# A change to a kernel

A Trainium2 kernel in raw Bass. Each change is traced through the code before it is run; then its result is given, and at the end why.

## The inputs

From the reference program:

~~~python
kernel_name = 'mk_metaformer_d1_conv_nchw2048_r4_f9501d'
_drawn_inputs = setup_inputs
def setup_inputs(seed: int=0):
    np.random.seed(seed)
    _w = jnp.asarray
    def _rec_inputs():
        import jax
        import jax.numpy as jnp
        _gk = jax.random.key(seed)
        x = -0.0003929 + 0.9999 * jax.random.normal(jax.random.fold_in(_gk, 1), (4, 512, 16, 32), jnp.float32)
        return x
    x = _rec_inputs()
    def _L0_conv_setup():
        import jax, jax.numpy as jnp
        import numpy as np
        B, L, H, D = (4, 512, 16, 32)
        KERNEL_SIZES = (3, 7, 15)
        C = H * D
        def _causal_dwconv(x_flat, w):
            k = w.shape[-1]
            return jax.lax.conv_general_dilated(x_flat, w, window_strides=(1,), padding=[(k - 1, 0)], dimension_numbers=('NCH', 'OIH', 'NCH'), feature_group_count=x_flat.shape[1])
        key = jax.random.key(seed)
        k0, k1, k2, k3, k4 = jax.random.split(key, 5)
        x = jax.random.normal(k0, (B, L, H, D), dtype=jnp.float32)
        w3 = jax.random.normal(k1, (C, 1, 3), dtype=jnp.float32) * 0.02
        w7 = jax.random.normal(k2, (C, 1, 7), dtype=jnp.float32) * 0.02
        w15 = jax.random.normal(k3, (C, 1, 15), dtype=jnp.float32) * 0.02
        bound = 1.0 / np.sqrt(3 * D)
        w_mix = jax.random.uniform(k4, (D, 3 * D), dtype=jnp.float32, minval=-bound, maxval=bound)
        return {'x': x, 'w3': w3, 'w7': w7, 'w15': w15, 'w_mix': w_mix}
    _L0_conv_all = _L0_conv_setup()
    _L0_conv_in = {k: v for k, v in _L0_conv_all.items() if k in ('w3', 'w7', 'w15', 'w_mix')}
    del _L0_conv_all
    def _L0_ffn_setup():
        import jax, jax.numpy as jnp
        import numpy as np
        NUM_EXPERTS = 8
        TOP_K = 2
        FFN_DIM = 512
        HIDDEN_DIM = 1024
        key = jax.random.key(seed)
        k0, k1, k2, k3, k4 = jax.random.split(key, 5)
        scale = 0.02
        return {'hidden_states': jax.random.normal(k0, (2, 256, FFN_DIM), dtype=jnp.float32), 'gate_w': jax.random.normal(k1, (NUM_EXPERTS, FFN_DIM), dtype=jnp.float32) * scale, 'w1': jax.random.normal(k2, (NUM_EXPERTS, FFN_DIM, HIDDEN_DIM), dtype=jnp.float32) * scale, 'w2': jax.random.normal(k3, (NUM_EXPERTS, HIDDEN_DIM, FFN_DIM), dtype=jnp.float32) * scale, 'w3': jax.random.normal(k4, (NUM_EXPERTS, FFN_DIM, HIDDEN_DIM), dtype=jnp.float32) * scale}
    _L0_ffn_all = _L0_ffn_setup()
    _L0_ffn_in = {k: v for k, v in _L0_ffn_all.items() if k in ('gate_w', 'w1', 'w2', 'w3')}
    del _L0_ffn_all
    return {'x': x, 'L0_conv_w3': _L0_conv_in['w3'], 'L0_conv_w7': _L0_conv_in['w7'], 'L0_conv_w15': _L0_conv_in['w15'], 'L0_conv_w_mix': _L0_conv_in['w_mix'], 'L0_ffn_gate_w': _L0_ffn_in['gate_w'], 'L0_ffn_w1': _L0_ffn_in['w1'], 'L0_ffn_w2': _L0_ffn_in['w2'], 'L0_ffn_w3': _L0_ffn_in['w3']}
def setup_inputs(seed=0):
    import zlib
    import numpy as np
    out = dict(_drawn_inputs(seed))
    spreads = {}
    factors = {'L0_conv_w3': 4.47, 'L0_conv_w7': 3.127}
    for name, (base, spread) in spreads.items():
        noise = np.random.default_rng([zlib.crc32(name.encode()), seed]).standard_normal(out[name].shape)
        drawn = base * np.exp(spread * noise) if base else spread * noise
        out[name] = jnp.asarray(drawn.astype(out[name].dtype))
    for name, factor in factors.items():
        out[name] = (out[name] * factor).astype(out[name].dtype)
    return out
~~~

## The kernel

This version passes the check below. Parts that the changes do not touch are left out, as marked.

~~~python
from contextlib import ExitStack
import concourse.bass as bass
from concourse import mybir
F32 = mybir.dt.float32
F32R = mybir.dt.float32r
I32 = mybir.dt.int32
ALU = mybir.AluOpType
ACT = mybir.ActivationFunctionType
AX_X = mybir.AxisListType.X
P = 128
NB = 4
L = 512
C = 512
NQ = L // P
D = 32
NBLK = C // D
TAPS = (3, 7, 15)
NS = len(TAPS)
LAGS = tuple(NQ * -(-(k + NQ - 1) // NQ) for k in TAPS)
PAD = max(LAGS) // NQ - 1
NG = C // P
NT = NB * NG
E = 8
# ... lines 24 to 31 stand in the diff
    taps_dram = (w3c, w7c, w15c)
    x_nat = x.rearrange("b (i q) h w -> b i q (h w)", q=NQ)
    out_nat = out.rearrange("b (i q) h w -> b i q (h w)", q=NQ)
    def raw_src(e, k):
        if k < 4:
            w = (w1, w3)[k % 2]
            cols = slice(512 * (k // 2), 512 * (k // 2) + 512)
            return w[bass.ds(e, 1), :, cols].rearrange("e (i q) n -> i (e q) n", q=NQ)
        rows = slice(512 * (k - 4), 512 * (k - 4) + 512)
        return w2[bass.ds(e, 1), rows, :].rearrange("e (c p) n -> p (e c) n", p=P)
    with ExitStack() as ctx:
        def sb(name, shape, dt=F32, c=ctx):
# ... lines 44 to 52 stand in the diff
        iota = sb("iota", [P, P])
# ... lines 54 to 65 stand in the diff
            mixw = sb("mixw", [D, NS * D], c=s)
            gatew = sb("gatew", [E, L], c=s)
            mix4 = sb("mix4", [D, NS, NQ, D], c=s)
            mixT = sb("mixT", [P, NS, D], c=s)
            same = sb("same", [P, P], c=s)
# ... lines 71 to 98 stand in the diff
            hT_lo = sb("hT_lo", [P, 2, 4, P], F32R, c=s)
            xg = sb("xg", [P, NQ, P], c=s)
# ... lines 101 to 107 stand in the diff
        st6 = sb("st6", [P, 6])
        mv = sb("mv", [P, 2])
        rstd_t = sb("rstd_t", [P, 1])
        B = [ctx.enter_context(nc.psum_tensor(f"bank{n}", [P, 512], F32)) for n in range(8)]
        x_in = [sem(f"x_in{b}") for b in range(NB)]
        x_blocks = sem("x_blocks")
        taps_in, small_in = sem("taps_in"), sem("small_in")
        taps_zeroed, consts = sem("taps_zeroed"), sem("consts")
        pool_step, dve_step = sem("pool_step"), sem("dve_step")
        mix4_ready, small_ps, small_out = sem("mix4_ready"), sem("small_ps"), sem("small_out")
        xt_ps0, xs_out, pads = sem("xt_ps0"), sem("xs_out"), sem("pads")
        mom_ready, mom_ps = sem("mom_ready"), sem("mom_ps")
        var_in, sd_out = sem("var_in"), sem("sd_out")
        xs_norm, wc_ready = sem("xs_norm"), sem("wc_ready")
        conv_ps, conv_out = sem("conv_ps"), sem("conv_out")
# ... lines 123 to 128 stand in the diff
        routed = sem("routed")
        raw_in = [sem(f"raw_in{k}") for k in range(UNITS)]
        hi_ready, lo_ready = sem("hi_ready"), sem("lo_ready")
        xg_in, xg_ps, xT_hi_out, xT_lo_out = sem("xg_in"), sem("xg_ps"), sem("xT_hi_out"), sem("xT_lo_out")
        unit_done = sem("unit_done")
# ... lines 134 to 143 stand in the diff
        def tokens(n):
            g, b = gb(n)
            return X[:, b, 4 * g:4 * g + 4, :, :].rearrange("p k q d -> p (k q d)")
# ... lines 147 to 160 stand in the diff
        def _(sp):
            for b in range(NB):
                if b >= 2:
                    sp.wait_ge(x_blocks, b - 1)
# ... lines 165 to 195 stand in the diff
        def _(pool):
            steps = [0]
            def then_next(ins):
                steps[0] += 1
                ins.then_inc(pool_step, 1)
                pool.wait_ge(pool_step, steps[0])
            for n in range(NS):
                pool.memset(taps[n][:], 0.0).then_inc(taps_zeroed, 1)
            pool.memset(xs[:, :, :, 0:PAD], 0.0).then_inc(pads, 1)
            then_next(pool.memset(ident[:], 0.0))
            pool.affine_select(out=ident[:], in_=ident[:], compare_op=ALU.not_equal, fill=1.0, base=0,
                               pattern=[[-1, P]], channel_multiplier=1).then_inc(consts, 1)
            then_next(pool.memset(same[:], 0.0))
            for a in range(NQ):
                v = same[:].rearrange("p (q m) -> p q m", q=NQ)
                then_next(pool.affine_select(out=v, in_=v, compare_op=ALU.not_equal, fill=1.0 / NQ,
                                             base=-D * a, pattern=[[0, NQ], [-1, D]], channel_multiplier=1))
            pool.memset(ones[:], 1.0).then_inc(consts, 1)
            pool.wait_ge(consts, 2)
            pool.affine_select(out=below[:], in_=ones[:], compare_op=ALU.is_gt, fill=0.0, base=0,
                               pattern=[[1, P]], channel_multiplier=-1).then_inc(consts, 1)
            pool.wait_ge(taps_in, 16 * NQ * NS)
            pool.wait_ge(small_out, 2)
            for n, v in enumerate(LAGS):
                for j in range(NS):
                    b0 = (j - n) % NS
                    nb = len(range(b0, NBLK, NS))
                    pool.tensor_tensor(
                        wc[n][:, b0::NS, :, :],
                        taps[n][:, b0::NS, ::-1].unsqueeze(3).broadcast_to([P, nb, v, D]),
                        mixT[:, j, :].unsqueeze(1).unsqueeze(1).broadcast_to([P, nb, v, D]),
                        ALU.mult).then_inc(wc_ready, 1)
            flat = dict(allow_small_or_imprecise_dtypes=True)
# ... lines 229 to 256 stand in the diff
            act.dma_start(gatew[:], gate_w).then_inc(small_in, 16)
            act.wait_ge(taps_zeroed, NS)
            for n, k in enumerate(TAPS):
                src = taps_dram[n].rearrange("(blk m) o k -> m blk (o k)", m=D)
                for p in range(NQ):
                    at = LAGS[n] - k - p
                    act.dma_start(taps[n][D * p:D * p + D, :, at:at + k], src).then_inc(taps_in, 16)
# ... lines 264 to 266 left out
            for n in range(NB * 4):
                b, k4 = n // 4, n % 4
                act.wait_ge(xt_ps0, n + 1)
                act.activation(xs[:, 4 * k4:4 * k4 + 4, b, PAD:], B[n % 4][:].rearrange("p (k i) -> p k i", i=P),
                               ACT.Copy).then_inc(xs_out, 1)
                if b >= 1 and k4 == 3:
                    deviation(b - 1)
            deviation(NB - 1)
            for i in range(STEPS):
                if i < NBLK:
                    act.wait_ge(conv_ps, i + 1)
                    if i >= 8:
                        act.wait_ge(ct_ps, 4 * (i // 4 - 1))
                    act.activation(cs[:, i % 8, :, :], B[i % 2][:].rearrange("p (b i) -> p b i", i=P),
                                   ACT.Copy).then_inc(conv_out, 1)
                n = i - 5
# ... lines 283 to 288 stand in the diff
                if 0 <= n < NT:
                    act.wait_ge(xn_ready, n + 1)
                    act.dma_start(xn_dram[P * col(n):P * col(n) + P, :],
                                  xnb[:, n % 2, :, :].rearrange("p q i -> p (q i)")).then_inc(xn_st[n % 2], 16)
                    act.wait_ge(xnT_ps, n + 1)
# ... lines 294 to 350 stand in the diff
            pe.wait_ge(consts, 1)
            pe.wait_ge(mix4_ready, 1)
            for j in range(NS):
                pe.transpose(B[5][:, D * j:D * j + D], mix4[:, j, :, :].rearrange("d q m -> d (q m)"), ident[0:D, 0:D])
            for q in range(NQ):
                ins = pe.transpose(B[5][:, P + E * q:P + E * q + E], gatew[:, q::NQ], ident[0:E, 0:E])
            ins.then_inc(small_ps, 1)
            def moments(b, k):
                pe.wait_ge(mom_ready, 2 * b + k + 1)
                pe.matmul(B[4 + k][:, NBLK * b:NBLK * b + NBLK], same[:], mom[:, (0, 4)[k], :],
# ... lines 361 to 363 left out
            for b in range(NB):
                pe.wait_ge(x_blocks, b + 1)
                for k4 in range(4):
# ... lines 367 to 369 left out
                    for k in range(4):
                        ins = pe.transpose(B[n % 4][:, P * k:P * k + P],
                                           X[:, b, 4 * k4 + k, :, :].rearrange("p q d -> p (q d)"), ident[:])
                    ins.then_inc(xt_ps0, 1)
# ... lines 374 to 378 left out
            def conv(i):
# ... lines 380 to 386 left out
                for a, (n, blk, d) in enumerate(parts):
                    ins = pe.matmul(B[i % 2][:].rearrange("p (b i) -> p b i", i=P),
# ... lines 389 to 391 left out
                ins.then_inc(conv_ps, 1)
            pe.wait_ge(xs_norm, NB)
            pe.wait_ge(pads, 1)
            for i in range(STEPS):
# ... lines 396 to 398 left out
                if 0 <= n < NT:
# ... lines 400 to 403 left out
                    for k in range(4):
                        ins = pe.transpose(B[2 + n % 2][:, P * k:P * k + P], cs[:, (4 * g + k) % 8, b, :], ident[:])
                    ins.then_inc(ct_ps, 1)
                n = i - 5
                if 0 <= n < NT:
                    g, b = gb(n)
                    pe.wait_ge(resid, n + 1)
                    if n >= 2:
                        pe.wait_ge(tok_out, n - 1)
                    for q in range(NQ):
                        ins = pe.transpose(B[4 + n % 2][:, P * q:P * q + P], xc[:, n % 2, q, :], ident[:])
                    ins.then_inc(tok_ps, 1)
                n = i - 6
                if 0 <= n < NT:
# ... lines 418 to 420 left out
                    for q in range(NQ):
                        ins = pe.transpose(B[6][:, P * q:P * q + P], xnb[:, n % 2, q, :], ident[:])
                    ins.then_inc(xnT_ps, 1)
                n = i - 7
                if 0 <= n < NT:
                    pe.wait_ge(xnT_out, n + 1)
                    for q in range(NQ):
                        ins = pe.matmul(B[7][:, E * col(n):E * col(n) + E], xnT[:, q, :], gateT[:, q, :],
                                        start=(q == 0), stop=(q == NQ - 1))
                    ins.then_inc(logit_ps, 1)
            pe.wait_ge(mask_ready, 1)
            pe.wait_ge(consts, CONSTS)
            masks = RT[6][:].rearrange("p t e -> p (t e)")
            pe.matmul(B[0][:, 0:P], below[:], masks, start=True, stop=True)
# ... lines 435 to 441 stand in the diff
                pe.wait_ge(xg_in, n * 16)
# ... lines 443 to 481 stand in the diff
                up(2)
# ... lines 483 to 513 stand in the diff
            def then_next(ins):
                steps[0] += 1
                ins.then_inc(dve_step, 1)
                dve.wait_ge(dve_step, steps[0])
            dve.wait_ge(small_in, 32)
            dve.tensor_copy(mix4[:], mixw[:].rearrange("d (j m) -> d j m", j=NS).unsqueeze(2)
                            .broadcast_to([D, NS, NQ, D])).then_inc(mix4_ready, 1)
            dve.wait_ge(small_ps, 1)
            dve.tensor_copy(mixT[:], B[5][:, 0:NS * D].rearrange("p (j d) -> p j d", d=D)).then_inc(small_out, 1)
            dve.tensor_copy(gateT[:], B[5][:, P:P + NQ * E].rearrange("p (q e) -> p q e", e=E)).then_inc(small_out, 1)
# ... lines 524 to 529 left out
            for b in range(NB):
                if b + 1 < NB:
                    to_blocks(b + 1)
                for k in range(NBLK):
                    if k % 4 == 0:
                        dve.wait_ge(xs_out, 4 * b + k // 4 + 1)
                    ins = dve.bn_stats(bn6[:, k, :], xs[:, k, b, PAD:])
# ... lines 537 to 539 left out
                dve.tensor_scalar(mean, mean, 0.5, None, ALU.mult).then_inc(mom_ready, 1)
# ... lines 541 to 547 left out
                dve.scalar_tensor_tensor(out=mom[:, 4, :], in0=var, scalar=1.0 / P, in1=dev,
                                         op0=ALU.mult, op1=ALU.add).then_inc(mom_ready, 1)
                dve.wait_ge(mom_ps, 2 * b + 2)
                dve.tensor_scalar(dev, B[5][:, NBLK * b:NBLK * b + NBLK], EPS_C, None, ALU.add).then_inc(var_in, 1)
                dve.wait_ge(sd_out, b + 1)
                then_next(dve.reciprocal(dev, dev))
                for k in range(NBLK):
                    ins = dve.tensor_scalar(xs[:, k, b, PAD:], xs[:, k, b, PAD:], mean_all[:, k:k + 1],
                                            dev[:, k:k + 1], ALU.subtract, ALU.mult)
                ins.then_inc(xs_norm, 1)
            for i in range(STEPS):
                n = i - 4
                if 0 <= n < NT:
# ... lines 561 to 564 left out
                    dve.tensor_tensor(xc[:, n % 2, :, :].rearrange("p q (k d) -> p k q d", d=D),
                                      B[2 + n % 2][:].rearrange("p (k q d) -> p k q d", q=NQ, d=D),
                                      X[:, b, 4 * g:4 * g + 4, :, :], ALU.add).then_inc(resid, 1)
                n = i - 5
                if 0 <= n < NT:
                    dve.wait_ge(tok_out, n + 1)
                    then_next(dve.bn_stats(st6[:], tokens(n)))
                    then_next(dve.bn_aggr(mv[:], st6[:]))
                    dve.tensor_scalar(rstd_t[:], mv[:, 1:2], EPS_T, None, ALU.add).then_inc(var_in, 1)
                    dve.wait_ge(sd_out, NB + n + 1)
                    then_next(dve.reciprocal(rstd_t[:], rstd_t[:]))
                    if n >= 2:
                        dve.wait_ge(xn_st[n % 2], 16 * (n // 2))
                        dve.wait_ge(xnT_ps, n - 1)
                    dve.tensor_scalar(xnb[:, n % 2, :, :].rearrange("p q i -> p (q i)"), tokens(n), mv[:, 0:1], rstd_t[:],
                                      ALU.subtract, ALU.mult).then_inc(xn_ready, 1)
            lg, ex, p, m1, m2, rest, both, before, base, sel = (RT[k][:] for k in range(10))
            scan = (RT[10][:], RT[11][:])
            def wide(v):
                return v.unsqueeze(2).broadcast_to([P, NT, E])
            ranks = rank8[:].unsqueeze(1).broadcast_to([P, NT, E])
            top, total, rsum, p1, p2, psum2, pick = (small[:, k, :] for k in range(7))
# ... lines 587 to 592 stand in the diff
            dve.tensor_tensor(ex, lg, wide(top), ALU.subtract).then_inc(ex_in, 1)
            def pick_first(values, biggest, mask):
                then_next(dve.tensor_tensor(sel, values, wide(biggest), ALU.is_equal))
                then_next(dve.tensor_tensor(sel, sel, ranks, ALU.mult))
                then_next(dve.tensor_reduce(pick, sel, AX_X, ALU.max))
                then_next(dve.tensor_tensor(mask, ranks, wide(pick), ALU.is_equal))
            pick_first(lg, top, m1)
            then_next(dve.scalar_tensor_tensor(out=rest, in0=m1, scalar=-3.0e38, in1=lg, op0=ALU.mult, op1=ALU.add))
            then_next(dve.tensor_reduce(top, rest, AX_X, ALU.max))
            pick_first(rest, top, m2)
            dve.tensor_tensor(both, m1, m2, ALU.add).then_inc(mask_ready, 1)
            dve.wait_ge(ex_out, 1)
            then_next(dve.tensor_reduce(total, ex, AX_X, ALU.add))
# ... lines 606 to 626 left out
            then_next(dve.tensor_tensor(over, cnt.unsqueeze(2).broadcast_to([P, E, 16]),
                                        thresholds[:].unsqueeze(1).broadcast_to([P, E, 16]), ALU.is_gt))
            then_next(dve.tensor_reduce(ntile, over, AX_X, ALU.add))
            then_next(dve.tensor_scalar(ntile, ntile, 1.0, None, ALU.max))
            then_next(dve.tensor_copy(end, ntile))
            for e in range(1, E):
                then_next(dve.tensor_tensor(end[:, e:e + 1], end[:, e:e + 1], end[:, e - 1:e], ALU.add))
            then_next(dve.tensor_tensor(start_t, end, ntile, ALU.subtract))
            then_next(dve.tensor_tensor(before, B[0][:, 0:NT * E].rearrange("p (t e) -> p t e", e=E), scan[a], ALU.add))
            then_next(dve.scalar_tensor_tensor(out=base, in0=start_t.unsqueeze(1).broadcast_to([P, NT, E]),
                                               scalar=float(P), in1=before, op0=ALU.mult, op1=ALU.add))
            for j, mask in enumerate((m1, m2)):
# ... lines 639 to 677 stand in the diff
                        for k in ks:
# ... lines 679 to 717 stand in the diff
    import numpy as _np
    import concourse.bacc as _bacc
    from concourse import mybir as _mybir
    from concourse.bass_utils import run_bass_kernel_spmd as _run
    nc = _bacc.Bacc("TRN2", target_bir_lowering=False, num_devices=1)
    arrays, args = {}, []
    for name in _INS:
        a = _np.ascontiguousarray(inputs[name])
        arrays[f"in_{name}"] = a
        args.append(nc.dram_tensor(f"in_{name}", a.shape, _mybir.dt.from_np(a.dtype), kind="ExternalInput").ap())
    args.append(nc.dram_tensor("out_x", inputs["x"].shape, F32, kind="ExternalOutput").ap())
# ... lines 729 to 731 left out
~~~

## The check

Each version is built for the chip and then run in the instruction-level simulator with its race detector on. The run must end, and the outputs must be finite and agree with the reference within bounds. A version can fail by a data race, a semaphore race, a deadlock, NaN or inf, wrong values, a read of memory that it has not written, or a refusal by the build. The simulator fills memory that was never written with NaN and refuses most reads of bytes that still belong to an earlier tile.

## Change 1, to the kernel above

~~~diff
--- before.py
+++ after.py
@@ -24,8 +24,9 @@
 HID = 1024
 TILES = NT * 2 + E - 1
 SLOT_TILES = TILES + 1
+POOL_UNITS = 5
 UNITS = 6
-RING = 9
+TOKENS = NT * P
 EPS_C = 1e-6
 EPS_T = 1e-5
 def metaformer(nc, x, w3c, w7c, w15c, w_mix, gate_w, w1, w2, w3, out):
@@ -44,9 +45,8 @@
             return c.enter_context(nc.sbuf_tensor(name, shape, dt))
         def sem(name):
             return ctx.enter_context(nc.semaphore(name))
-        xn_dram = nc.dram_tensor("xn_rows", [NT * P, L], F32, kind="Internal").ap()
-        y_dram = nc.dram_tensor("expert_rows", [TILES * P, L], F32, kind="Internal").ap()
-        X = sb("X", [P, NB, NBLK, NQ, D])
+        xn_dram = nc.dram_tensor("xn_rows", [TOKENS, L], F32, kind="Internal").ap()
+        acc_dram = nc.dram_tensor("acc_rows", [TOKENS + P, L], F32, kind="Internal").ap()
         ident = sb("ident", [P, P])
         below = sb("below", [P, P])
         ones = sb("ones", [P, P])
@@ -54,12 +54,28 @@
         thresholds = sb("thresholds", [P, 16])
         rank8 = sb("rank8", [P, E])
         tokid = sb("tokid", [P, NT])
+        spare = sb("spare", [P, SLOT_TILES])
         gates = sb("gates", [P, 2, NT])
-        slot_i = sb("slot_i", [P, 2, NT], I32)
         src_i = sb("src_i", [P, SLOT_TILES], I32)
-        tile_expert = sb("tile_expert", [1, SLOT_TILES], I32)
+        dst_i = sb("dst_i", [P, SLOT_TILES], I32)
+        slot_gate = sb("slot_gate", [P, SLOT_TILES])
+        gather_at = sb("gather_at", [P, 1], I32)
+        add_at = sb("add_at", [P, 1], I32)
+        tile_units = sb("tile_units", [1, TILES], I32)
         tile_last = sb("tile_last", [1, TILES], I32)
-        release = sb("release", [1, E, UNITS], I32)
+        with ExitStack() as s:
+            X = sb("X", [P, NB, NBLK, NQ, D], c=s)
+        with ExitStack() as s:
+            RT = [sb(f"rt{n}", [P, NT, E], c=s) for n in range(12)]
+            small = sb("small", [P, 10, 16], c=s)
+            cmp = sb("cmp", [P, SLOT_TILES * E], c=s)
+            sl_i = sb("sl_i", [P, 2, 2 * NT], I32, c=s)
+            sl_f = sb("sl_f", [P, 2, 2 * NT], c=s)
+            ohr = sb("ohr", [P, 2, P], c=s)
+        with ExitStack() as s:
+            sb("held0", [P, 2048 * 2], c=s)
+            oht = sb("oht", [P, 2 * NT, 2, SLOT_TILES], c=s)
+        sb("held1", [P, NB * NBLK * P])
         with ExitStack() as s:
             xin = sb("xin", [P, 2, NQ, C], c=s)
             taps = [sb(f"taps{n}", [P, NBLK, v], c=s) for n, v in enumerate(LAGS)]
@@ -71,28 +87,18 @@
             wc = [sb(f"wc{n}", [P, NBLK, v, D], c=s) for n, v in enumerate(LAGS)]
             xs = sb("xs", [P, NBLK, NB, PAD + P], c=s)
         with ExitStack() as s:
-            w_lo = sb("w_lo", [P, RING, 4, 512], F32R, c=s)
-            w_hi = sb("w_hi", [P, RING, 4, 512], F32R, c=s)
+            w_raw = sb("w_raw", [P, UNITS, 4, 512], c=s)
+            w_lo = sb("w_lo", [P, UNITS, 4, 512], F32R, c=s)
+            w_hi = sb("w_hi", [P, UNITS, 4, 512], F32R, c=s)
         with ExitStack() as s:
-            w_raw = sb("w_raw", [P, RING, 4, 512], c=s)
-        with ExitStack() as s:
-            yb = sb("yb", [P, 4, 2, L], c=s)
-            res = sb("res", [P, 2, NQ, P], c=s)
+            rows = sb("rows", [P, 2, NG, L], c=s)
             ot = sb("ot", [P, 2, NQ, C], c=s)
-        sb("held", [P, RING * 4 * 512 * 2])
+        sb("held2", [P, 3 * UNITS * 4 * 512])
         with ExitStack() as s:
             cs = sb("cs", [P, 8, NB, P], c=s)
             xnb = sb("xnb", [P, 2, NQ, P], c=s)
             xnT = sb("xnT", [P, NQ, P], c=s)
             xc = sb("xc", [P, 2, NQ, P], c=s)
-        with ExitStack() as s:
-            RT = [sb(f"rt{n}", [P, NT, E], c=s) for n in range(12)]
-            small = sb("small", [P, 10, 16], c=s)
-            cmp = sb("cmp", [P, SLOT_TILES * E], c=s)
-            ohr = sb("ohr", [P, 2, P], c=s)
-            oht = sb("oht", [P, 2, SLOT_TILES], c=s)
-            sl_i = sb("sl_i", [P, 2, 2 * NT], I32, c=s)
-            sl_f = sb("sl_f", [P, 2, 2 * NT], c=s)
         with ExitStack() as s:
             h = sb("h", [P, 2, 512], c=s)
             hT_hi = sb("hT_hi", [P, 2, 4, P], F32R, c=s)
@@ -101,7 +107,7 @@
             xT_hi = sb("xT_hi", [P, NQ, P], F32R, c=s)
             xT_lo = sb("xT_lo", [P, NQ, P], F32R, c=s)
             y = sb("y", [P, L], c=s)
-        sb("held2", [P, 26 * 256])
+        sb("held3", [P, 26 * 256])
         gateT = sb("gateT", [P, NQ, E])
         bn6 = sb("bn6", [P, NBLK, 6])
         mom = sb("mom", [P, 6, NBLK])
@@ -123,6 +129,9 @@
         ct_ps, resid = sem("ct_ps"), sem("resid")
         tok_ps, tok_out, xn_ready = sem("tok_ps"), sem("tok_out"), sem("xn_ready")
         xn_st = [sem("xn_st0"), sem("xn_st1")]
+        acc_st = [sem("acc_st0"), sem("acc_st1")]
+        spare_st = sem("spare_st")
+        gather_index, add_index = sem("gather_index"), sem("add_index")
         xnT_ps, xnT_out, logit_ps = sem("xnT_ps"), sem("xnT_out"), sem("logit_ps")
         ex_in, ex_out = sem("ex_in"), sem("ex_out")
         mask_ready, count_ps, onehot, src_ps = sem("mask_ready"), sem("count_ps"), sem("onehot"), sem("src_ps")
@@ -134,10 +143,11 @@
         silu_out, h_out, hT_ps, hT_hi_out, hT_lo_out = (sem("silu_out"), sem("h_out"), sem("hT_ps"),
                                                         sem("hT_hi_out"), sem("hT_lo_out"))
         y_out, y_st = sem("y_out"), sem("y_st")
-        yb_in = [sem(f"yb_in{n}") for n in range(4)]
-        res_out, res_ps, ot_out = sem("res_out"), sem("res_ps"), sem("ot_out")
+        all_added = sem("all_added")
+        rows_in = [sem("rows_in0"), sem("rows_in1")]
+        rows_ps, ot_out = sem("rows_ps"), sem("ot_out")
         out_st = [sem("out_st0"), sem("out_st1")]
-        CONSTS = 7
+        CONSTS = 8
         STEPS = NBLK + 7
         def gb(n):
             return n // NB, n % NB
@@ -147,14 +157,12 @@
         def col(n):
             g, b = gb(n)
             return NG * b + g
-        def place(w, e, k):
-            return w[:, bass.ds((e * UNITS + k) % RING, 1), :, :].rearrange("p o c n -> p (o c n)")
         def high_half(eng, e, k):
             eng.wait_ge(raw_in[k], (e + 1) * 16)
-            eng.activation(place(w_hi, e, k), place(w_raw, e, k), ACT.Copy).then_inc(hi_ready, 1)
+            eng.activation(w_hi[:, k, :, :], w_raw[:, k, :, :], ACT.Copy).then_inc(hi_ready, 1)
         def low_half(eng, e, k):
             eng.wait_ge(hi_ready, e * UNITS + (k + 1))
-            eng.tensor_tensor(place(w_lo, e, k), place(w_raw, e, k), place(w_hi, e, k),
+            eng.tensor_tensor(w_lo[:, k, :, :], w_raw[:, k, :, :], w_hi[:, k, :, :],
                               ALU.subtract).then_inc(lo_ready, 1)
         block = ctx.enter_context(nc.Block())
         @block.sync
@@ -165,31 +173,26 @@
                 sp.dma_start(xin[:, b % 2, :, :], x_nat[b]).then_inc(x_in[b], 16)
             sp.wait_ge(x_blocks, NB)
             def load_unit(e, k):
-                later = not isinstance(e, int)
-                v = e * UNITS + k
-                back, kk = divmod(UNITS * 2 + k - RING, UNITS)
-                if later or e >= 1:
-                    sp.wait_ge(lo_ready, v - (UNITS - 1))
-                if later or e >= 2 - back:
-                    sp.wait_ge(unit_done, sp.value_load(
-                        release[0:1, bass.ds(e - (2 - back), 1), kk:kk + 1].rearrange("o e k -> o (e k)"),
-                        min_val=1, max_val=UNITS * (TILES + 1)))
-                sp.dma_start(w_raw[:, bass.ds(v % RING, 1), :, :].rearrange("p o c n -> p (o c) n"),
-                             raw_src(e, k)).then_inc(raw_in[k], 16)
+                sp.dma_start(w_raw[:, k, :, :], raw_src(e, k)).then_inc(raw_in[k], 16)
             for k in range(UNITS):
                 if k == 2:
                     sp.wait_ge(conv_ps, NBLK)
                 load_unit(0, k)
-            for k in range(UNITS):
-                if k == RING - UNITS:
-                    sp.wait_ge(routed, 2)
-                load_unit(1, k)
-            with sp.Fori(2, E) as e:
+            with sp.Fori(1, E) as e:
                 for k in range(UNITS):
+                    sp.wait_ge(lo_ready, e * UNITS + (k + 1 - UNITS))
                     load_unit(e, k)
+            sp.wait_ge(all_added, 1)
+            def load_rows(b):
+                sp.dma_start(rows[:, b % 2, :, :], acc_dram[C * b:C * b + C, :].rearrange("(g p) l -> p g l", p=P)
+                             ).then_inc(rows_in[b % 2], 16)
+            load_rows(0)
+            load_rows(1)
             for b in range(NB):
                 sp.wait_ge(ot_out, NG * (b + 1))
                 sp.dma_start(out_nat[b], ot[:, b % 2, :, :]).then_inc(out_st[b % 2], 16)
+                if b + 2 < NB:
+                    load_rows(b + 2)
             for n in range(2):
                 sp.wait_ge(out_st[n], 16 * (NB // 2))
         @block.gpsimd
@@ -229,28 +232,42 @@
             pool.iota(iota[:], pattern=[[1, P]], base=0, channel_multiplier=0, **flat).then_inc(consts, 1)
             pool.iota(thresholds[:], pattern=[[P, 16]], base=0, channel_multiplier=0, **flat).then_inc(consts, 1)
             pool.iota(rank8[:], pattern=[[-1, E]], base=E, channel_multiplier=0, **flat).then_inc(consts, 1)
-            pool.iota(tokid[:], pattern=[[P, NT]], base=0, channel_multiplier=1, **flat).then_inc(consts, 1)
-            for k in range(4):
+            pool.iota(spare[:], pattern=[[0, SLOT_TILES]], base=TOKENS + 1, channel_multiplier=1,
+                      **flat).then_inc(consts, 1)
+            pool.iota(tokid[:], pattern=[[P, NT]], base=1, channel_multiplier=1, **flat).then_inc(consts, 1)
+            for k in range(POOL_UNITS):
                 low_half(pool, 0, k)
-            pool.wait_ge(routed, 2)
+            def gather():
+                pool.indirect_dma_start(
+                    out=xg[:].rearrange("p q i -> p (q i)"), out_offset=None, in_=xn_dram,
+                    in_offset=bass.IndirectOffsetOnAxis(ap=gather_at[:, 0:1], axis=0)).then_inc(xg_in, 16)
+            def pool_tile(t, t1, added):
+                pool.wait_ge(xg_ps, t1)
+                pool.wait_ge(routed, 2)
+                pool.tensor_copy(gather_at[:], src_i[:, bass.ds(t1, 1)]).then_inc(gather_index, 1)
+                pool.wait_ge(xn_st[1], 16 * NT // 2)
+                pool.wait_ge(gather_index, t1)
+                gather()
+                pool.tensor_copy(add_at[:], dst_i[:, bass.ds(t, 1)]).then_inc(add_index, 1)
+                pool.wait_ge(spare_st, 16)
+                pool.wait_ge(add_index, t1)
+                pool.wait_ge(y_out, t1)
+                pool.indirect_dma_start(
+                    out=acc_dram, out_offset=bass.IndirectOffsetOnAxis(ap=add_at[:, 0:1], axis=0),
+                    in_=y[:], in_offset=None, compute_op=ALU.add).then_inc(y_st, 16)
+                pool.wait_ge(y_st, added)
             for n in range(2):
                 pool.wait_ge(xn_st[n], 16 * NT // 2)
-            for t in range(SLOT_TILES):
-                if t >= 1:
-                    pool.wait_ge(xg_ps, t)
-                pool.indirect_dma_start(
-                    out=xg[:].rearrange("p q i -> p (q i)"), out_offset=None, in_=xn_dram,
-                    in_offset=bass.IndirectOffsetOnAxis(ap=src_i[:, t:t + 1], axis=0),
-                ).then_inc(xg_in, 16)
-            pool.wait_ge(y_st, 16 * TILES)
-            for n in range(NT):
-                if n >= 4:
-                    pool.wait_ge(res_out, n - 3)
-                for j in range(2):
-                    pool.indirect_dma_start(
-                        out=yb[:, n % 4, j, :], out_offset=None, in_=y_dram,
-                        in_offset=bass.IndirectOffsetOnAxis(ap=slot_i[:, j, n:n + 1], axis=0),
-                    ).then_inc(yb_in[n % 4], 16)
+                pool.wait_ge(acc_st[n], 16 * NT // 2)
+            then_next(pool.tensor_copy(gather_at[:], src_i[:, 0:1]))
+            gather()
+            pool_tile(0, 1, 16)
+            with pool.Fori(1, TILES) as t:
+                live = pool.value_load(tile_units[0:1, bass.ds(t, 1)], min_val=0, max_val=UNITS * E)
+                with pool.If_ne(live.val, 0):
+                    pool_tile(t, pool.snap(t + 1), pool.snap(t * 16 + 16))
+                    pool.nop()
+            pool.sem_inc(all_added, 1)
         @block.scalar
         def _(act):
             act.dma_start(mixw[:], w_mix).then_inc(small_in, 16)
@@ -283,6 +300,10 @@
                 if 0 <= n < NT:
                     act.wait_ge(tok_ps, n + 1)
                     act.activation(tokens(n), B[4 + n % 2][:], ACT.Copy).then_inc(tok_out, 1)
+                    act.wait_ge(tok_out, n + 1)
+                    act.dma_start(acc_dram[P * col(n):P * col(n) + P, :], tokens(n)).then_inc(acc_st[n % 2], 16)
+                    if n == 0:
+                        act.dma_start(acc_dram[TOKENS:, :], tokens(0)).then_inc(spare_st, 16)
                     act.wait_ge(var_in, NB + n + 1)
                     act.activation(rstd_t[:], rstd_t[:], ACT.Sqrt).then_inc(sd_out, 1)
                 n = i - 6
@@ -294,57 +315,56 @@
                     if n >= 1:
                         act.wait_ge(logit_ps, n)
                     act.activation(xnT[:].rearrange("p q i -> p (q i)"), B[6][:], ACT.Copy).then_inc(xnT_out, 1)
+                if i >= STEPS - UNITS:
+                    if i == STEPS - UNITS:
+                        act.wait_ge(conv_ps, NBLK)
+                    high_half(act, 0, i - (STEPS - UNITS))
             act.wait_ge(ex_in, 1)
             act.activation(RT[1][:], RT[1][:], ACT.Exp).then_inc(ex_out, 1)
-            for k in range(UNITS):
-                high_half(act, 0, k)
             act.wait_ge(xg_ps, 1)
             act.activation(xT_hi[:], B[6][:].rearrange("p (q i) -> p q i", i=P), ACT.Copy).then_inc(xT_hi_out, 1)
-            def act_tile(t, first=False):
-                e = act.value_load(tile_expert[0:1, bass.ds(t, 1)], min_val=0, max_val=E - 1)
+            def act_tile(t, e):
                 last = act.value_load(tile_last[0:1, bass.ds(t, 1)], min_val=0, max_val=1)
                 def next_expert(*ks):
                     with act.If_ne(last.val, 0):
                         for k in ks:
+                            act.wait_ge(unit_done, t * UNITS + (k + 1))
                             high_half(act, e + 1, k)
                 def silu(j):
-                    act.wait_ge(unit_done, t * UNITS + (2 * j + 2))
-                    if not first:
-                        act.wait_ge(hT_ps, t * 2 + (j - 1))
+                    act.wait_ge(unit_done, t * UNITS + (2 * j + 1))
                     act.activation(h[:, j, :], B[2 * j][:], ACT.Silu).then_inc(silu_out, 1)
                 def hi(j):
                     act.wait_ge(hT_ps, t * 2 + (j + 1))
-                    if not first:
-                        act.wait_ge(unit_done, t * UNITS + j)
                     act.activation(hT_hi[:, j, :, :], B[4 + j][:].rearrange("p (c n) -> p c n", n=P),
                                    ACT.Copy).then_inc(hT_hi_out, 1)
-                next_expert(0)
                 silu(0)
-                next_expert(1, 2)
+                next_expert(0, 1)
                 silu(1)
                 hi(0)
-                next_expert(3)
+                next_expert(2)
                 act.wait_ge(xg_ps, t + 2)
                 act.activation(xT_hi[:], B[6][:].rearrange("p (q i) -> p q i", i=P),
                                ACT.Copy).then_inc(xT_hi_out, 1)
+                next_expert(3)
                 hi(1)
                 next_expert(4)
-                act.wait_ge(unit_done, t * UNITS + (UNITS + 1))
-                if not first:
+                act.wait_ge(unit_done, t * UNITS + UNITS)
+                if not isinstance(t, int):
                     act.wait_ge(y_st, t * 16)
-                act.activation(y[:], B[7][:], ACT.Copy).then_inc(y_out, 1)
-                act.wait_ge(y_out, t + 1)
-                act.dma_start(y_dram[bass.ds(t * P, P), :], y[:]).then_inc(y_st, 16)
+                act.activation(y[:].rearrange("p (q i) -> p q i", i=P), B[7][:].rearrange("p (i q) -> p q i", q=NQ), ACT.Copy, scale=slot_gate[:, bass.ds(t, 1)]).then_inc(y_out, 1)
                 next_expert(5)
-            act_tile(0, first=True)
+            act_tile(0, 0)
             with act.Fori(1, TILES) as t:
-                act_tile(t)
+                live = act.value_load(tile_units[0:1, bass.ds(t, 1)], min_val=0, max_val=UNITS * E)
+                with act.If_ne(live.val, 0):
+                    act_tile(t, live // UNITS)
+                    act.nop()
             for m in range(NT):
                 b, g = m // NG, m % NG
-                act.wait_ge(res_ps, m + 1)
+                act.wait_ge(rows_ps, m + 1)
                 if b >= 2:
                     act.wait_ge(out_st[b % 2], 16 * (b // 2))
-                act.activation(ot[:, b % 2, :, P * g:P * g + P], B[m % 2][:].rearrange("p (q n) -> p q n", n=P),
+                act.activation(ot[:, b % 2, :, P * g:P * g + P], B[m % 4][:].rearrange("p (q n) -> p q n", n=P),
                                ACT.Copy).then_inc(ot_out, 1)
         @block.tensor
         def _(pe):
@@ -435,7 +455,7 @@
             pe.matmul(B[1][:, 0:P], ones[:], masks, start=True, stop=True).then_inc(count_ps, 1)
             for a in range(2 * NT):
                 pe.wait_ge(onehot, a + 1)
-                ins = pe.matmul(B[2][:, 0:SLOT_TILES], ohr[:, a % 2, :], oht[:, a % 2, :],
+                ins = pe.matmul(B[2][:, 0:2 * SLOT_TILES], ohr[:, a % 2, :], oht[:, a, :, :].rearrange("p v t -> p (v t)"),
                                 start=(a == 0), stop=(a == 2 * NT - 1))
                 ins.then_inc(src_ps, 1)
             def turn_tokens(n):
@@ -443,39 +463,27 @@
                 for q in range(NQ):
                     ins = pe.transpose(B[6][:, P * q:P * q + P], xg[:, q, :], ident[:])
                 ins.then_inc(xg_ps, 1)
-            def product(bank, stat_hi, stat_lo, slot, c, start, stop):
-                hi, lo = (w[:, bass.ds(slot, 1), c, :].rearrange("p o n -> p (o n)") for w in (w_hi, w_lo))
+            def product(bank, stat_hi, stat_lo, k, c, start, stop):
+                hi, lo = w_hi[:, k, c, :], w_lo[:, k, c, :]
                 pe.matmul(B[bank][:], stat_hi, hi, start=start, stop=False)
                 pe.matmul(B[bank][:], stat_hi, lo, start=False, stop=False)
                 return pe.matmul(B[bank][:], stat_lo, hi, start=False, stop=stop)
-            def pe_tile(t, first=False):
-                e = pe.value_load(tile_expert[0:1, bass.ds(t, 1)], min_val=0, max_val=E - 1)
-                slots = []
-                def weights(k):
-                    v = pe.snap(e * UNITS + k)
-                    pe.wait_ge(hi_ready, v + 1)
-                    pe.wait_ge(lo_ready, v + 1)
-                    return v % RING
+            def pe_tile(t, units):
                 def up(k):
-                    slot = weights(k)
-                    if not first:
-                        pe.wait_ge((silu_out, h_out)[k % 2], t * 2 + (k // 2 - 1))
+                    pe.wait_ge(lo_ready, units + k)
                     for c in range(4):
-                        ins = product(k, xT_hi[:, c, :], xT_lo[:, c, :], slot, c, c == 0, c == 3)
+                        ins = product(k, xT_hi[:, c, :], xT_lo[:, c, :], k, c, c == 0, c == 3)
                     ins.then_inc(unit_done, 1)
                 def turn_h(j):
                     pe.wait_ge(h_out, t * 2 + (j + 1))
-                    if not first:
-                        pe.wait_ge(hT_lo_out, t * 2 + (j - 1))
                     for c in range(4):
                         ins = pe.transpose(B[4 + j][:, P * c:P * c + P], h[:, j, P * c:P * c + P], ident[:])
                     ins.then_inc(hT_ps, 1)
-                def down(j, chunks, slot):
+                def down(j, chunks):
                     for c in chunks:
-                        ins = product(7, hT_hi[:, j, c, :], hT_lo[:, j, c, :], slot, c,
+                        ins = product(7, hT_hi[:, j, c, :], hT_lo[:, j, c, :], 4 + j, c,
                                       j == 0 and c == 0, j == 1 and c == 3)
                     return ins
-                pe.wait_ge(xT_hi_out, t + 1)
                 pe.wait_ge(xT_lo_out, t + 1)
                 up(0)
                 up(1)
@@ -483,31 +491,30 @@
                 turn_h(0)
                 up(3)
                 turn_tokens(t + 2)
-                slot = weights(4)
-                pe.wait_ge(hT_hi_out, t * 2 + 1)
+                pe.wait_ge(lo_ready, units + 4)
                 pe.wait_ge(hT_lo_out, t * 2 + 1)
-                if not first:
+                if not isinstance(t, int):
                     pe.wait_ge(y_out, t)
-                down(0, (0, 1), slot)
+                down(0, (0, 1))
                 turn_h(1)
-                down(0, (2, 3), slot).then_inc(unit_done, 1)
-                slot = weights(5)
-                pe.wait_ge(hT_hi_out, t * 2 + 2)
+                down(0, (2, 3)).then_inc(unit_done, 1)
+                pe.wait_ge(lo_ready, units + 5)
                 pe.wait_ge(hT_lo_out, t * 2 + 2)
-                down(1, range(4), slot).then_inc(unit_done, 1)
-            pe.wait_ge(routed, 2)
-            pe.sem_inc(unit_done, 1)
+                down(1, range(4)).then_inc(unit_done, 1)
             turn_tokens(1)
-            pe_tile(0, first=True)
+            pe_tile(0, 1)
             with pe.Fori(1, TILES) as t:
-                pe_tile(t)
+                units = pe.value_load(tile_units[0:1, bass.ds(t, 1)], min_val=0, max_val=UNITS * E)
+                with pe.If_ne(units.val, 0):
+                    pe_tile(t, units)
             for m in range(NT):
-                pe.wait_ge(res_out, m + 1)
-                if m >= 2:
-                    pe.wait_ge(ot_out, m - 1)
+                b, g = m // NG, m % NG
+                pe.wait_ge(rows_in[b % 2], 16 * (b // 2 + 1))
+                if m >= 4:
+                    pe.wait_ge(ot_out, m - 3)
                 for q in range(NQ):
-                    ins = pe.transpose(B[m % 2][:, P * q:P * q + P], res[:, m % 2, q, :], ident[:])
-                ins.then_inc(res_ps, 1)
+                    ins = pe.transpose(B[m % 4][:, P * q:P * q + P], rows[:, b % 2, g, P * q:P * q + P], ident[:])
+                ins.then_inc(rows_ps, 1)
         @block.vector
         def _(dve):
             steps = [0]
@@ -587,6 +594,8 @@
             cnt, ntile, end = (small[:, 7 + k, 0:E] for k in range(3))
             start_t = small[:, 7, E:2 * E]
             dve.wait_ge(logit_ps, NT)
+            for n in range(2):
+                dve.wait_ge(acc_st[n], 16 * 7)
             dve.wait_ge(consts, CONSTS)
             then_next(dve.tensor_copy(lg, B[7][:, 0:NT * E].rearrange("p (t e) -> p t e", e=E)))
             then_next(dve.tensor_reduce(top, lg, AX_X, ALU.max))
@@ -639,39 +648,49 @@
                 then_next(dve.tensor_tensor(sel, base, mask, ALU.mult))
                 then_next(dve.tensor_reduce(p1, sel, AX_X, ALU.add))
                 then_next(dve.tensor_copy(sl_i[:, 1, NT * j:NT * j + NT], p1))
-                dve.tensor_copy(slot_i[:, j, :], p1)
             then_next(dve.tensor_scalar(sl_i[:, 0, :], sl_i[:, 1, :], 7, None, ALU.arith_shift_right))
             then_next(dve.tensor_copy(sl_f[:, 0, :], sl_i[:, 0, :]))
             then_next(dve.tensor_scalar(sl_i[:, 0, :], sl_i[:, 1, :], P - 1, None, ALU.bitwise_and))
             then_next(dve.tensor_copy(sl_f[:, 1, :], sl_i[:, 0, :]))
+            hot, weighted = oht[:, :, 0, :], oht[:, :, 1, :]
+            then_next(dve.tensor_tensor(hot, iota[:, 0:SLOT_TILES].unsqueeze(1).broadcast_to([P, 2 * NT, SLOT_TILES]),
+                                        sl_f[:, 0, :].unsqueeze(2).broadcast_to([P, 2 * NT, SLOT_TILES]), ALU.is_equal))
+            then_next(dve.tensor_tensor(weighted, hot, gates[:].rearrange("p j t -> p (j t)").unsqueeze(2)
+                                        .broadcast_to([P, 2 * NT, SLOT_TILES]), ALU.mult))
+            for j in range(2):
+                ins = dve.tensor_tensor(hot[:, NT * j:NT * j + NT, :], hot[:, NT * j:NT * j + NT, :],
+                                        tokid[:].unsqueeze(2).broadcast_to([P, NT, SLOT_TILES]), ALU.mult)
+            then_next(ins)
             for a in range(2 * NT):
                 if a >= 2:
                     dve.wait_ge(src_ps, a - 1)
-                dve.tensor_scalar(ohr[:, a % 2, :], iota[:], sl_f[:, 1, a:a + 1], None, ALU.is_equal)
-                dve.tensor_scalar(oht[:, a % 2, :], iota[:, 0:SLOT_TILES], sl_f[:, 0, a:a + 1],
-                                  tokid[:, a % NT:a % NT + 1], ALU.is_equal, ALU.mult).then_inc(onehot, 1)
+                dve.tensor_scalar(ohr[:, a % 2, :], iota[:], sl_f[:, 1, a:a + 1], None,
+                                  ALU.is_equal).then_inc(onehot, 1)
             passed = cmp[0:1, :].rearrange("p (t e) -> p t e", e=E)
             then_next(dve.tensor_tensor(passed, iota[0:1, 0:SLOT_TILES].unsqueeze(2).broadcast_to([1, SLOT_TILES, E]),
                                         end[0:1, :].unsqueeze(1).broadcast_to([1, SLOT_TILES, E]), ALU.is_ge))
             te = sl_f[0:1, :, :].rearrange("p a n -> p (a n)")[:, 0:SLOT_TILES]
             then_next(dve.tensor_reduce(te, passed, AX_X, ALU.add))
+            flag, units = cmp[0:1, 0:TILES], cmp[0:1, P:P + TILES]
+            dve.tensor_scalar(flag, te[:, 0:TILES], float(E), None, ALU.is_lt)
+            then_next(dve.tensor_scalar(units, te[:, 0:TILES], float(UNITS), 1.0, ALU.mult, ALU.add))
+            dve.tensor_tensor(tile_units[:], units, flag, ALU.mult)
             then_next(dve.tensor_scalar(te, te, float(E - 1), None, ALU.min))
-            then_next(dve.tensor_copy(tile_expert[:], te))
-            dve.tensor_tensor(tile_last[:], te[:, 1:], te[:, 0:TILES], ALU.subtract)
-            ends = cmp[0:1, 0:E]
-            upto = cmp[0:1, E:E + E * UNITS].rearrange("p (e k) -> p e k", k=UNITS)
-            then_next(dve.tensor_scalar(ends, end[0:1, :], float(UNITS), 2.0 - UNITS, ALU.mult, ALU.add))
-            then_next(dve.tensor_tensor(upto, ends.unsqueeze(2).broadcast_to([1, E, UNITS]),
-                                        iota[0:1, 0:UNITS].unsqueeze(1).broadcast_to([1, E, UNITS]), ALU.add))
-            dve.tensor_scalar(release[:], upto, 1.0, None, ALU.max).then_inc(routed, 1)
+            dve.tensor_tensor(tile_last[:], te[:, 1:], te[:, 0:TILES], ALU.subtract).then_inc(routed, 1)
             dve.wait_ge(src_ps, 2 * NT)
-            dve.tensor_copy(src_i[:], B[2][:, 0:SLOT_TILES]).then_inc(routed, 1)
+            number, empty = cmp[:, 0:SLOT_TILES], cmp[:, P:P + SLOT_TILES]
+            dve.tensor_copy(slot_gate[:], B[2][:, SLOT_TILES:2 * SLOT_TILES])
+            then_next(dve.tensor_copy(number, B[2][:, 0:SLOT_TILES]))
+            dve.tensor_scalar(src_i[:], number, 1.0, 0.0, ALU.subtract, ALU.max)
+            then_next(dve.tensor_scalar(empty, number, 0.0, None, ALU.is_equal))
+            then_next(dve.tensor_tensor(empty, empty, spare[:], ALU.mult))
+            dve.scalar_tensor_tensor(out=dst_i[:], in0=number, scalar=-1.0, in1=empty,
+                                     op0=ALU.add, op1=ALU.add).then_inc(routed, 1)
             def xT_rest(n):
                 dve.wait_ge(xT_hi_out, n)
                 dve.tensor_tensor(xT_lo[:], B[6][:].rearrange("p (q i) -> p q i", i=P), xT_hi[:],
                                   ALU.subtract).then_inc(xT_lo_out, 1)
-            def dve_tile(t):
-                e = dve.value_load(tile_expert[0:1, bass.ds(t, 1)], min_val=0, max_val=E - 1)
+            def dve_tile(t, e):
                 last = dve.value_load(tile_last[0:1, bass.ds(t, 1)], min_val=0, max_val=1)
                 def next_expert(*ks):
                     with dve.If_ne(last.val, 0):
@@ -679,39 +698,32 @@
                             low_half(dve, e + 1, k)
                 def gate_up(j):
                     dve.wait_ge(silu_out, t * 2 + (j + 1))
-                    dve.wait_ge(unit_done, t * UNITS + (2 * j + 3))
+                    dve.wait_ge(unit_done, t * UNITS + (2 * j + 2))
                     dve.tensor_tensor(h[:, j, :], B[2 * j + 1][:], h[:, j, :], ALU.mult).then_inc(h_out, 1)
                 def rest_of_hT(j):
                     dve.wait_ge(hT_hi_out, t * 2 + (j + 1))
                     dve.tensor_tensor(hT_lo[:, j, :, :], B[4 + j][:].rearrange("p (c n) -> p c n", n=P),
                                       hT_hi[:, j, :, :], ALU.subtract).then_inc(hT_lo_out, 1)
-                next_expert(0)
                 gate_up(0)
-                next_expert(1, 2)
+                next_expert(0, 1)
                 rest_of_hT(0)
                 gate_up(1)
+                next_expert(2)
+                xT_rest(t + 2)
                 next_expert(3)
-                xT_rest(t + 2)
                 rest_of_hT(1)
                 next_expert(4, 5)
             xT_rest(1)
-            dve.wait_ge(lo_ready, 4)
-            for k in range(4, UNITS):
+            if POOL_UNITS < UNITS:
+                dve.wait_ge(lo_ready, POOL_UNITS)
+            for k in range(POOL_UNITS, UNITS):
                 low_half(dve, 0, k)
-            dve_tile(0)
+            dve_tile(0, 0)
             with dve.Fori(1, TILES) as t:
-                dve_tile(t)
-            for m in range(NT):
-                b, g = m // NG, m % NG
-                dve.wait_ge(yb_in[m % 4], 32 * (m // 4 + 1))
-                if m >= 2:
-                    dve.wait_ge(res_ps, m - 1)
-                r = res[:, m % 2, :, :]
-                rows = [yb[:, m % 4, j, :].rearrange("p (i q) -> p q i", q=NQ) for j in range(2)]
-                then_next(dve.scalar_tensor_tensor(out=r, in0=rows[0], scalar=gates[:, 0, m:m + 1],
-                                                   in1=tokens(NB * g + b).rearrange("p (q i) -> p q i", q=NQ), op0=ALU.mult, op1=ALU.add))
-                dve.scalar_tensor_tensor(out=r, in0=rows[1], scalar=gates[:, 1, m:m + 1], in1=r,
-                                         op0=ALU.mult, op1=ALU.add).then_inc(res_out, 1)
+                live = dve.value_load(tile_units[0:1, bass.ds(t, 1)], min_val=0, max_val=UNITS * E)
+                with dve.If_ne(live.val, 0):
+                    dve_tile(t, live // UNITS)
+                    dve.nop()
 _INS = ["x", "L0_conv_w3", "L0_conv_w7", "L0_conv_w15", "L0_conv_w_mix", "L0_ffn_gate_w",
         "L0_ffn_w1", "L0_ffn_w2", "L0_ffn_w3"]
 def kernel(**inputs):
~~~

### Trace

1. The diff, in order.
- Constants: `POOL_UNITS = 5`, `TOKENS = NT * P` = 2048. `RING` goes. TILES = 16*2+8-1 = 39, SLOT_TILES = 40.
- DRAM: `y_dram` goes, `acc_dram` [2176, 512] comes.
- SBUF: new `spare`, `dst_i`, `slot_gate`, `gather_at`, `add_at`, `tile_units`. `RT`, `small`, `cmp`, `sl_*`, `ohr`, `oht` now overlay `X`. Weights have six fixed slots. `rows` and `ot` overlay `w_raw`.
- Semaphores: new `acc_st`, `spare_st`, `gather_index`, `add_index`, `all_added`, `rows_in`, `rows_ps`. CONSTS is 8.
- SP: simpler `load_unit`, then `load_rows`.
- Pool: `spare` iota, five low halves, `gather`, `pool_tile`, a guarded loop.
- ACT: accumulator stores, early high halves, gate-scaled `y`.
- PE: B[2] widened to 80 columns, several waits dropped, the last transposes read `rows`.
- DVE: `acc_st` waits, batched one-hots, new `src_i`, `dst_i`, `slot_gate`; the final combine is removed.

2. Space and overlays. `X` is 4*16*4*32*4 = 32768 bytes. The first overlay is 6144+640+1280+256+256+1024 = 9600 bytes, below `held0` at 16384. `oht` is 32*2*40*4 = 10240 bytes, spanning 16384 to 26624, inside `held1`'s 32768. `rows` plus `ot` is 32768 bytes, inside the 49152 of `w_raw`. The sizes fit.

3. When may `RT` overwrite `X`? ACT stores `tokens(n)` to `acc_dram` on `acc_st[n % 2]`, eight DMAs per semaphore, so the full count is 128. DVE waits `dve.wait_ge(acc_st[n], 16 * 7)`, which is 112. The accumulator store for n = 14 reads b = 2, k = 12 to 15, bytes 22528 to 24576, under `oht`. No wait on that store's own full count precedes DVE's writes. Nothing throttles those stores either, so later increments can fill the 112: the Trainium skill's DMA page says two in-flight DMAs sharing a semaphore can satisfy an intermediate count early. The spare store also reads `tokens(0)`, bytes 0 to 2048, under RT[0], and only Pool waits `spare_st`.

4. Does anything soften step 3? On ACT's queue, xn store 13 is issued after acc store 14, and DVE waits for it at n = 15 through `xn_st[1]` >= 112. The DMA page says a later descriptor on one engine's queue implies that earlier ones have finished reading, so the reads are probably over in practice. No semaphore of the store itself proves it. This remains a possible B or C, not a certain physical failure.

5. Weights. SP refills slot k for expert e after `lo_ready` >= 6e+k-5; for e = 1, k = 0 that is 1, the low half of unit 0. `high_half(act, e + 1, k)` comes after `unit_done` >= 6t+k+1, so PE has finished with `w_hi` and `w_lo` slot k. PE's `lo_ready` >= units+k with units = 6e+1 counts unit k of expert e. Pool makes counts 1 to 5, and DVE waits for 5 before making the sixth. Counts agree.

6. PSUM with the dropped waits. B[0] of tile t follows PE's own wait on `h_out` in tile t-1, which follows both SiLU reads and the multiply reads of B[1] and B[3]. B[4+j] follows `hT_lo_out` of t-1. B[7] waits `y_out` >= t. These closures are in the printed lines.

7. Routing into Pool. The removed hunk holds `pool.wait_ge(routed, 2)` straight after the low halves. Who orders the first read of `src_i` now? The new sequence is `low_half` for five units, `xn_st[n]` >= 128, `acc_st[n]` >= 128, then `then_next(pool.tensor_copy(gather_at[:], src_i[:, 0:1]))`, then `gather()`. The only `routed` wait left on Pool is inside `pool_tile`, called afterwards and guarding column t1 = 1 onward.

8. Could an earlier Pool wait imply the write of `src_i`? `low_half(pool, 0, k)` waits `hi_ready` 1 to 5. ACT makes those inside its conv loop at i = STEPS-6 onward, before its `ex_in` wait. `xn_st` and `acc_st` come from stores in the same loop. None depends on DVE's routing.

9. When does DVE write `src_i`? After `logit_ps` >= 16 come the top-two selection, the counts, the slot arithmetic, 32 `ohr` one-hots paced by `src_ps`, then `dve.wait_ge(src_ps, 2 * NT)`, and only then `dve.tensor_scalar(src_i[:], number, 1.0, 0.0, ...)`. Pool needs just its five low halves and the last xn and acc stores, which land about 2 µs after issue. DVE's chain is dozens of dependent instructions, so Pool reads first.

10. Does `src_i` hold anything before that? It is allocated in the outer context, outside every overlay, and its sole writer in the printed lines is that late DVE instruction. Pool therefore copies never-written bytes into `gather_at` and feeds them to `gather()` as row indices into 2048 rows. A NaN-filled index is also not a valid row.

11. Later reads by comparison. `dst_i` is read in `pool_tile(0, ...)` after its `routed` wait. Pool reads `tile_units` after that call. `slot_gate` is read by ACT after PE's work on gathered rows; the intended chain runs through `gather`, so the early gather breaks that too. ACT's and PE's loads of `tile_last` and `tile_units` have no `routed` wait of their own and leaned on the same chain.

12. Final tail. `all_added` follows Pool's last `y_st` wait; `load_rows(b + 2)` follows `ot_out` >= 4(b+1), after PE has read that `rows` half. The tail closes.

13. Weighing. The overlay waits of step 3 are a possible race. The missing `routed` wait is met on essentially every schedule: Pool reads column 0 of `src_i` before its only write, and the gather uses it as an index. The same pair is also an unordered read and write, but the read comes first in time and finds unwritten memory, so a read of never-written data is expected first, with a data race as the alternative report.

Verdict before the run: it reads memory that it has not written, or goes out of bounds (chance of passing: 4 in 100).

### Result

The version read memory that it had not written, or went out of bounds.

~~~text
RuntimeError: Attempt to read data for sbuf tensor src_i (id: 15) accessed memory that's uninitialized
~~~

## Trying a fix

Steps 7 to 10 found this fault: the uninitialized `src_i` in the message is column 0, copied to `gather_at` before `routed` reaches 2. A wait belongs before that copy. Step 3's early count of 112 and unwaited `spare_st` are mended too.

~~~diff
--- before.py
+++ after.py
@@ -260,4 +260,5 @@
                 pool.wait_ge(xn_st[n], 16 * NT // 2)
                 pool.wait_ge(acc_st[n], 16 * NT // 2)
+            pool.wait_ge(routed, 2)
             then_next(pool.tensor_copy(gather_at[:], src_i[:, 0:1]))
             gather()
@@ -596,5 +597,6 @@
             dve.wait_ge(logit_ps, NT)
             for n in range(2):
-                dve.wait_ge(acc_st[n], 16 * 7)
+                dve.wait_ge(acc_st[n], 16 * NT // 2)
+            dve.wait_ge(spare_st, 16)
             dve.wait_ge(consts, CONSTS)
             then_next(dve.tensor_copy(lg, B[7][:, 0:NT * E].rearrange("p (t e) -> p t e", e=E)))
~~~

The new Pool wait follows DVE's last routing write, so the first gather reads finished indices, and the reads of `tile_last`, `tile_units` and `slot_gate` inherit that order. Each `acc_st` receives eight increments of 16, so 128 is reachable, and `spare_st` reaches 16; ACT issues all these stores without needing DVE's routing, so no cycle appears. The remaining risk is a fault in the tile loops or the accumulating scatter, which the early stop hid. A pass is likely. Chance of passing: 84 in 100.

The patched version passed the check.

The run confirms that the patched version passes the check; it was not run on a chip. `pool.wait_ge(routed, 2)` cures the fault. The other hunk was not tested alone and adds more order than needed: "Step 3's early count of 112 and unwaited `spare_st` are mended too" names no fault, since DVE's `xn_st[1]` wait already covers those reads of `X`. It gives up the overlap of routing with the landing of accumulator store 15.

## Why change 1 failed

A read must be ordered after the write that fills its bytes; the rule comes from the code and the message, and the Trainium skill's overview says that engines run in parallel and synchronize only through semaphores. Before the change, the removed `pool.wait_ge(routed, 2)` after the low halves protected every gather. A chip would be harmed too: stale bytes could become row indices (not run).

The trace in hindsight. Steps 7 to 10 decided it. Step 3 is false in "bytes 0 to 2048, under RT[0]": one RT tile is 16*8*4 = 512 bytes, so the store's source lies under RT[0] to RT[3]. It is also false in "Nothing throttles those stores either": before acc store n, for n >= 4, ACT has waited for `xn_ready` >= n-1, and DVE makes that count only after xn store n-4, issued after acc store n-3, has its full count on `xn_st`. Step 4 is too weak in "the reads are probably over". Xn store 13 follows acc store 14 and the spare store on ACT's queue, and DVE awaits its full count through `xn_st[1]` >= 112. All three move 128 partitions and so use all 16 DMA engines, and within each ring a later write comes after an earlier read. Acc store 15 may still be in flight, but it reads bytes 30720 to 32768, above the end of `oht` at 26624. That closes the race left possible in steps 3, 4 and 13, so the patched version's wider `acc_st` wait and its `spare_st` wait were not needed for it. Step 11 is false in "the early gather breaks that too": in tile 0 ACT waits for `xg_ps` >= 2 before it reads `slot_gate`, PE makes that count only after the second gather, and Pool issues that gather after its `routed` wait inside `pool_tile`. The same chain orders the first `tile_units` loads of ACT and PE. Only ACT's first `tile_last` load lacked an order, and it has one once the first gather follows `routed`. Step 9's relative timing was an estimate, borne out.

To carry over. When a straight-line sequence is split into a prologue plus a helper, check that a wait moved into the helper still precedes the prologue's own first read of the same buffer; here column 0 of `src_i` was read before the helper's `routed` wait.
